# A change to a kernel

A Trainium2 kernel in raw Bass. Each change is traced through the code before it is run; then its result is given, and at the end why.

## The inputs

From the reference program:

~~~python
kernel_name = 'mk_conv_preact_d2_conv_nhwc64_85dc10'
_drawn_inputs = setup_inputs
def setup_inputs(seed: int = 0):
    np.random.seed(seed)
    _w = jnp.asarray
    def _rec_inputs():
        import jax
        import jax.numpy as jnp
        _gk = jax.random.key(seed)
        x = -0.000125 + 0.9999 * jax.random.normal(jax.random.fold_in(_gk, 1), (8, 256, 256, 64), jnp.float32)
        return x
    x = _rec_inputs()
    def _L0_conv_setup():
        import jax, jax.numpy as jnp
        import numpy as np
        MODES = 16
        DIMS = 2
        WIDTH = 64
        key = jax.random.key(seed)
        k1, k2, k3, k4 = jax.random.split(key, 4)
        scale = 1.0 / (np.sqrt(2.0) * WIDTH * WIDTH)
        bound = np.sqrt(1.0 / WIDTH)
        x = jax.random.normal(k1, (8, 256, 256, WIDTH), dtype=jnp.float32)
        conv = scale * jax.random.normal(k2, (2, MODES, MODES, WIDTH, WIDTH), dtype=jnp.float32)
        skip_kernel = jax.random.uniform(k3, (WIDTH, WIDTH), minval=-bound, maxval=bound, dtype=jnp.float32)
        skip_bias = jax.random.uniform(k4, (WIDTH,), minval=-bound, maxval=bound, dtype=jnp.float32)
        return {'x': x, 'conv': conv, 'skip_kernel': skip_kernel, 'skip_bias': skip_bias}
    _L0_conv_all = _L0_conv_setup()
    _L0_conv_in = {k: v for k, v in _L0_conv_all.items() if k in ('conv', 'skip_kernel', 'skip_bias', )}
    del _L0_conv_all
    def _L1_conv_setup():
        import jax, jax.numpy as jnp
        import numpy as np
        def _complex_matmul_2d(a, w):
            wr, wi = (w[..., 0], w[..., 1])
            ar, ai = (jnp.real(a), jnp.imag(a))
            out_r = jnp.einsum('bixy,ioxy->boxy', ar, wr) - jnp.einsum('bixy,ioxy->boxy', ai, wi)
            out_i = jnp.einsum('bixy,ioxy->boxy', ai, wr) + jnp.einsum('bixy,ioxy->boxy', ar, wi)
            return out_r + 1j * out_i
        key = jax.random.key(seed)
        ks = jax.random.split(key, 5)
        B, M, N, C, NM = (16, 256, 256, 64, 32)
        x = jax.random.normal(ks[0], (B, M, N, C), dtype=jnp.float32)
        fw_scale = 1.0 / (C * C) ** 0.5 * 0.5
        fw1 = jax.random.normal(ks[1], (C, C, NM, NM, 2), dtype=jnp.float32) * fw_scale
        fw2 = jax.random.normal(ks[2], (C, C, NM, NM, 2), dtype=jnp.float32) * fw_scale
        W = jax.random.normal(ks[3], (C, C), dtype=jnp.float32) * (1.0 / C ** 0.5)
        b = jnp.zeros((C,), dtype=jnp.float32)
        return {'x': x, 'fw1': fw1, 'fw2': fw2, 'W': W, 'b': b}
    _L1_conv_all = _L1_conv_setup()
    _L1_conv_in = {k: v for k, v in _L1_conv_all.items() if k in ('fw1', 'fw2', 'W', 'b', )}
    del _L1_conv_all
    return {
        "x": x,
        "L0_conv_conv": _L0_conv_in["conv"],
        "L0_conv_skip_kernel": _L0_conv_in["skip_kernel"],
        "L0_conv_skip_bias": _L0_conv_in["skip_bias"],
        "L1_conv_fw1": _L1_conv_in["fw1"],
        "L1_conv_fw2": _L1_conv_in["fw2"],
        "L1_conv_W": _L1_conv_in["W"],
        "L1_conv_b": _L1_conv_in["b"],
    }
def setup_inputs(seed=0):
    import zlib
    import numpy as np
    out = dict(_drawn_inputs(seed))
    spreads = {'L1_conv_b': (0.0, 0.1)}
    factors = {'L0_conv_conv': 200.0, 'L1_conv_fw1': 200.0, 'L1_conv_fw2': 200.0, 'L1_conv_W': 200.0}
    for name, (base, spread) in spreads.items():
        noise = np.random.default_rng([zlib.crc32(name.encode()), seed]).standard_normal(out[name].shape)
        drawn = base * np.exp(spread * noise) if base else spread * noise
        out[name] = jnp.asarray(drawn.astype(out[name].dtype))
    for name, factor in factors.items():
        out[name] = (out[name] * factor).astype(out[name].dtype)
    return out
~~~

## The kernel

This version passes the check below. Parts that the changes do not touch are left out, as marked.

~~~python
from contextlib import ExitStack
import numpy as np
import concourse.bass as bass
from concourse import mybir
F32 = mybir.dt.float32
F16 = mybir.dt.float16
ALU = mybir.AluOpType
ACT = mybir.ActivationFunctionType
AX = mybir.AxisListType
N = 256
C = 64
P = 128
HALVES = N // P
K0 = 16
K1 = 32
EPS = 1e-5
CW = 16
# ... lines 18 to 24 stand in the diff
    def sb(self, name, shape, dt=F32):
        return self.stack.enter_context(self.nc.sbuf_tensor(name, shape, dt))
    def ps(self, name, shape, dt=F32):
        return self.stack.enter_context(self.nc.psum_tensor(name, shape, dt))
    def sem(self, name):
        return self.stack.enter_context(self.nc.semaphore(name))
    def __enter__(self):
        return self
    def __exit__(self, *e):
        return self.stack.__exit__(*e)
def load_constants(nc, pairs):
    with Memory(nc) as m:
        landed = m.sem("constants_landed")
        with nc.Block() as block:
            @block.sync
            def _(sp):
                for dst, src in pairs:
                    sp.dma_start(dst, src).then_inc(landed, 16)
                sp.wait_ge(landed, 16 * len(pairs))
def pass_1(nc, B, x, modes_x, gram, rows_dft, cols_dft, eye):
    with Memory(nc) as m:
        stage = [[m.sb(f"stage{s}_{i}", [P, CW, C]) for i in range(QUADS)] for s in range(2)]
        parts = [m.sb(f"parts{s}", [P, QUADS, CW, 2 * C], F16) for s in range(2)]
        rows = [m.sb(f"rows{i}", [P, C, P]) for i in range(2)]
        turned = m.sb("rows_turned", [P, P, C])
        modes = m.sb("modes", [P, K1 // 2, 2 * K1])
        row_ps = [m.ps(f"row_ps{i}", [P, ROW_W, C]) for i in range(2)]
        gram_ps = m.ps("gram_ps", [P, 512])
        turn_ps = [m.ps(f"turn_ps{i}", [P, TURN_C, P]) for i in range(2)]
        mode_ps = [m.ps(f"mode_ps{i}", [P, K1 // 4, 2 * K1]) for i in range(2)]
        landed = [[m.sem(f"stage_landed{s}_{i}") for i in range(QUADS)] for s in range(2)]
# ... lines 56 to 72 left out
        def images(eng, image):
            image(0, 0, False, False)
            with eng.Fori(0, (B - 2) // 2) as n:
# ... lines 76 to 79 left out
        def _(sp):
            with sp.Fori(0, B) as b:
                for t in range(STEPS):
                    for i in range(QUADS):
                        hh, blk = divmod(i, 2)
                        sp.wait_ge(low, (b * STEPS + t) * QUADS + i + 1)
                        sp.dma_start(
                            stage[t % 2][i][:, :, :],
                            x[bass.ds(b, 1), hh * P:(hh + 1) * P, blk * P + t * CW:blk * P + (t + 1) * CW, :]
                            .rearrange("o h w c -> h (o w) c")).then_inc(landed[t % 2][i], 16)
# ... lines 90 to 92 left out
        def _(act):
            def split(b, t, i):
                act.wait_ge(landed[t % 2][i], 16 * (b * (STEPS // 2) + t // 2 + 1))
                if i == 0:
                    act.wait_ge(parts_used, b * STEPS + t + 1)
                nc.scalar.activation(parts[t % 2][:, i, :, 0:C], stage[t % 2][i][:, :, :], ACT.Copy).then_inc(high, 1)
            def take_rows(b, parity, t, lag):
# ... lines 100 to 103 left out
                nc.scalar.activation(rows[parity][:, :, j:j + ROW_W], row_ps[0][:, :, :].rearrange("p w c -> p c w"),
                                     ACT.Copy).then_inc(rows_taken[0], 1)
            def take_turn(b, s):
# ... lines 107 to 110 left out
                nc.scalar.activation(turned[:, :, c:c + TURN_C], turn_ps[0][:, :, :].rearrange("p c n -> p n c"),
                                     ACT.Copy).then_inc(turn_taken[0], 1)
            def take_modes(b):
                act.wait_ge(modes_ready, 2 * b + 2)
                act.wait_ge(modes_stored, 32 * b + 1)
                nc.scalar.activation(modes[:, 0:K1 // 4, :], mode_ps[0][:, :, :], ACT.Copy,
                                     scale=1 / 256).then_inc(modes_taken, 1)
            def store_modes(b, last):
                act.wait_ge(modes_taken, 2 * b + 4)
                for q in range(2):
                    dst = modes_x[b:b + 1] if last else modes_x[bass.ds(b, 1), :, :, :, :]
# ... lines 122 to 143 left out
            act.sem_inc(modes_stored, 1)
# ... lines 145 to 153 left out
        def _(dve):
            dve.sem_inc(low, 2 * QUADS)
            dve.sem_inc(gram_taken, 1)
            dve.sem_inc(modes_taken, 2)
            for i in range(2):
                dve.sem_inc(rows_taken[i], 1)
                dve.sem_inc(turn_taken[i], 1)
            dve.sem_inc(parts_used, 2)
            dve.sem_inc(modes_ready, 1)
# ... lines 163 to 167 left out
            def take_rows(b, parity, t, lag):
# ... lines 169 to 172 left out
                nc.vector.tensor_copy(rows[parity][:, :, j:j + ROW_W],
# ... lines 174 to 181 left out
            def take_gram(b):
                dve.wait_ge(parts_used, (b + 1) * STEPS + 2)
                nc.vector.tensor_copy(gram[:, bass.ds(b, 1), :].rearrange("p o c -> p (o c)"),
# ... lines 185 to 218 left out
        def _(pe):
# ... lines 220 to 247 left out
            def turn(b, parity, s):
# ... lines 249 to 251 left out
                for i in range(2):
                    pe.wait_ge(turn_taken[i], b * TURN_STEPS + s + 1)
                    for c in range(TURN_C):
                        last = nc.tensor.transpose(turn_ps[i][:, c, :],
                                                   rows[parity][:, (2 * s + i) * TURN_C + c, :], eye[:, :])
                    last.then_inc(turn_ready, 1)
            def columns(b, s):
# ... lines 259 to 261 left out
                for kp in range(s * KP_STEP, (s + 1) * KP_STEP):
                    i, j = divmod(kp, KP // 2)
# ... lines 264 to 266 left out
                    for blk in range(2):
                        for ri in range(2):
                            at = blk * C + ri * K1 + 2 * kp
                            last = nc.tensor.matmul(mode_ps[i][:, j, :],
                                                    turned[:, at:at + 2, :].rearrange("p k c -> p (k c)"),
# ... lines 272 to 274 left out
                        last.then_inc(modes_ready, 1)
            def image(b, parity, lag, last):
                for t in range(STEPS):
                    for half in range(2):
                        row_products(b, t, half)
                        gram_products(b, t, half)
                        s = 2 * t + half
                        if lag and s < TURN_STEPS:
                            turn(b - 1, 1 - parity, s)
                        elif lag:
                            columns(b - 1, s - TURN_STEPS)
            pe.sem_inc(turn_ready, 2 * TURN_STEPS)
            images(pe, image)
            for s in range(TURN_STEPS):
                turn(B - 1, 1, s)
            for s in range(HALF_STEPS - TURN_STEPS):
# ... lines 291 to 298 stand in the diff
    MB = 32
    XB = 8
    xm = x1_modes
    with Memory(nc) as m:
        products = m.sb("products", [P, B, C])
        scratch = m.sb("scratch", [P, B, C])
        sums = m.sb("sums", [P, 2, B])
        means = m.sb("means", [P, 2, B])
        var = m.sb("var", [P, B])
        std = m.sb("std", [P, B])
        rstd = m.sb("rstd", [P, B])
        shift = m.sb("shift", [P, B])
        A = m.sb("A", [P, B, C])
        const = m.sb("const", [C, B])
        mixed_in = m.sb("mixed_in", [P, MODES, 2, B])
        weights = [fw_first[:, :, :, :].rearrange("p o x y -> p (o x y)")[:, i * MC * C:(i + 1) * MC * C]
                   .rearrange("p (m o) -> p m o", o=C) for i in range(2)]
        S = m.sb("S", [C, 2, K0, B, K0])
# ... lines 317 to 322 left out
        zeros = m.sb("zeros", [B * (K1 - K0), (ROWS - COS_0) * C], F16)
        ps_products = m.ps("ps_products", [P, 512])
        ps_small = m.ps("ps_small", [P, 512])
        ps_mix = [m.ps(f"ps_mix{i}", [P, 512]) for i in range(2)]
        ps_apply = [m.ps(f"ps_apply{i}", [P, 512]) for i in range(2)]
        ps_plane = [m.ps(f"ps_plane{i}", [P, XB, C]) for i in range(2)]
        modes_landed = m.sem("modes_landed")
        fw_landed = m.sem("fw_first_landed")
# ... lines 331 to 355 left out
        zeroed = m.sem("plane_zeroed")
        zeros_stored = m.sem("zeros_stored")
# ... lines 358 to 362 left out
        BANKS = MODES // MB
        PIECES = 4 * B
        def piece(t):
            b, q = divmod(t, 4)
            return xm[0:C, b, :, :, :].rearrange("c x r y -> c (x r y)")[:, q * 512:(q + 1) * 512]
        def pieces_of(bank):
            return range(bank * PIECES // BANKS, (bank + 1) * PIECES // BANKS)
        def plane_slots(t):
            plane, q = divmod(t, K0 // XB)
            return [plane_parts[:, plane, part, q * XB:(q + 1) * XB, :] for part in range(2)]
        @block.sync
        def _(sp):
            for b in range(B):
                sp.dma_start(xm[0:C, b, :, :, :], modes_x[b]).then_inc(modes_landed, 16)
                sp.dma_start(xm[C:, b, 0:K0, :, :], modes_x[b, :, 0:K0]).then_inc(modes_landed, 16)
            for k in range(MODES // MC):
                if k >= 2:
                    sp.wait_ge(mix_ready, (k - 1) * MC // MB)
                for r in range(2):
                    sp.dma_start(
                        weights[k % 2][r * C:(r + 1) * C, :, :],
                        w["conv"][r].rearrange("x y i o -> i (x y) o")[:, k * MC:(k + 1) * MC, :],
# ... lines 385 to 391 stand in the diff
                    for part in range(2):
                        sp.dma_start(planes_d[:, part, g, 0:K0, row:row + K0 - first, :].rearrange("b y k c -> b y (k c)"),
                                     plane_parts[:, plane, part, first:, :].rearrange("p k c -> p (k c)"),
                                     ).then_inc(planes_stored, 16)
            for b in range(B):
                sp.wait_ge(x1_ready[b % 2], b // 2 + 1)
                sp.dma_start(xm[C:2 * C, b, :, :, :], xm[0:C, b, :, :, :]).then_inc(x1_copied, 16)
            sp.wait_ge(x1_copied, 16 * B)
            sp.wait_ge(planes_stored, 16 * 8)
            sp.wait_ge(fw_landed, 32)
        @block.gpsimd
        def _(pool):
            nc.gpsimd.memset(zeros[:, :], 0.0).then_inc(zeroed, 1)
            pool.wait_ge(zeroed, 1)
            for d, other in ((slice(0, C), 1), (slice(C, P), 0)):
                nc.gpsimd.memset(apply[d, :, :, :, other], 0.0).then_inc(zeroed, 1)
            pool.wait_ge(zeroed, 3)
            for part in range(2):
                for g in range(2):
                    pool.dma_start(planes_d[:, part, g, K0:K1, COS_0:ROWS, :].rearrange("b y k c -> b y (k c)"),
                                   zeros[:, :]).then_inc(zeros_stored, 16)
# ... lines 413 to 416 left out
            pool.wait_ge(zeros_stored, 16 * 4)
        @block.scalar
        def _(act):
            for n in range(2):
                act.wait_ge(var_ready, n + 1)
                nc.scalar.activation(std[0:P >> n, :], var[0:P >> n, :], ACT.Sqrt).then_inc(std_ready, 1)
                if n == 1:
                    act.wait_ge(centered, 1)
                    for b in range(1, B, 2):
                        v = xm[0:C, b, :, :, :].rearrange("p x r y -> p (x r y)")
                        nc.scalar.activation(v, v, ACT.Copy, scale=rstd[0:C, b:b + 1]).then_inc(x1_ready[1], 1)
                    break
                def high(t):
                    nc.scalar.activation(xm_parts[t % 2][:, 0, :], piece(t), ACT.Copy, scale=1 / 16).then_inc(xm_high, 1)
# ... lines 431 to 433 left out
                for t in range(PIECES):
                    act.wait_ge(U_ready, t + 1)
                    nc.scalar.activation(piece(t), ps_apply[t % 2][0:C, :], ACT.Copy).then_inc(U_taken, 1)
                    if t + 2 < PIECES:
                        high(t + 2)
                for t in range(6):
# ... lines 440 to 442 left out
                    for dst in (plane_slots(t)[0], planes[t % 2][:, :, :]):
                        nc.scalar.activation(dst, ps_plane[t % 2][0:B * K0, :, :], ACT.Copy).then_inc(plane_taken, 1)
        @block.vector
        def _(dve):
            count = [0]
            def step(ins):
# ... lines 449 to 451 left out
            def norm(n, rows):
                dve.wait_ge(means_ready, n + 1)
                step(nc.vector.tensor_copy(means[0:rows, :, :].rearrange("p s b -> p (s b)"), ps_small[0:rows, 0:2 * B]))
                step(nc.vector.tensor_tensor(var[0:rows, :], means[0:rows, 0, :], means[0:rows, 0, :], ALU.mult))
                step(nc.vector.tensor_tensor(var[0:rows, :], means[0:rows, 1, :], var[0:rows, :], ALU.subtract))
                nc.vector.tensor_scalar(var[0:rows, :], var[0:rows, :], 0.0, EPS, ALU.max, ALU.add).then_inc(var_ready, 1)
                dve.wait_ge(std_ready, n + 1)
                step(nc.vector.reciprocal(rstd[0:rows, :], std[0:rows, :]))
                step(nc.vector.tensor_tensor(std[0:rows, :], rstd[0:rows, :], rstd[0:rows, :], ALU.mult))
                step(nc.vector.tensor_tensor(std[0:rows, :], std[0:rows, :], var[0:rows, :], ALU.mult))
                step(nc.vector.tensor_scalar(std[0:rows, :], std[0:rows, :], -0.5, 1.5, ALU.mult, ALU.add))
                step(nc.vector.tensor_tensor(rstd[0:rows, :], rstd[0:rows, :], std[0:rows, :], ALU.mult))
                nc.vector.scalar_tensor_tensor(out=shift[0:rows, :], in0=means[0:rows, 0, :], scalar=-1.0,
                                               in1=rstd[0:rows, :], op0=ALU.mult, op1=ALU.mult).then_inc(shift_ready, 1)
                dve.wait_ge(shift_ready, n + 1)
            dve.wait_ge(products_ready, 1)
            step(nc.vector.tensor_copy(products[:, :, :].rearrange("p b c -> p (b c)"), ps_products[:, 0:B * C]))
            for b in range(B):
                ins = nc.vector.tensor_tensor(scratch[:, b, :], products[:, b, :], w["eye_twice"][:, :], ALU.mult)
            step(ins)
            step(nc.vector.tensor_reduce(sums[:, 1, :], scratch[:, :, :], AX.X, ALU.add))
            step(nc.vector.tensor_scalar(sums[:, 1, :], sums[:, 1, :], 1 / N / N, None, ALU.mult))
# ... lines 474 to 476 left out
            for b in range(B):
                ins = nc.vector.scalar_tensor_tensor(out=A[:, b, :], in0=w["skip"][:, :], scalar=rstd[:, b:b + 1],
                                                     in1=w["eye_twice"][:, :], op0=ALU.mult, op1=ALU.add)
            ins.then_inc(A_ready, 1)
            for b in range(B):
                for d in range(2):
                    rows = slice(d * C, (d + 1) * C)
                    for r in range(2):
                        src = xm[rows, b, 0:K0, r if d == 0 else 1 - r, 0:K0]
                        dst = mixed_in[rows, :, r, b].rearrange("p (x y) -> p x y", x=K0)
                        nc.vector.tensor_scalar(dst, src, rstd[rows, b:b + 1], -1.0 if (d, r) == (1, 0) else 1.0,
                                                ALU.mult, ALU.mult)
            dve.wait_ge(const_ready, 1)
            step(nc.vector.tensor_scalar(const[:, :], ps_small[0:C, 64:64 + B], w["skip_bias"][:, 0:1], float(N),
                                         ALU.add, ALU.mult))
            for d in range(2):
                rows = slice(d * C, (d + 1) * C)
                ins = nc.vector.scalar_tensor_tensor(out=mixed_in[rows, 0, d, :], in0=shift[rows, :], scalar=float(N),
                                                     in1=mixed_in[rows, 0, d, :], op0=ALU.mult, op1=ALU.add)
                step(ins)
            dve.sem_inc(input_ready, 1)
            halves = [slice(0, C), slice(C, P)]
            for j, d in enumerate(halves):
                ins = nc.vector.tensor_scalar(apply[d, :, 0, :, j], A[d, :, :], 16.0, None, ALU.mult)
            step(ins)
# ... lines 502 to 508 left out
            for t in range(BANKS):
# ... lines 510 to 522 left out
            dve.wait_ge(mix_taken, BANKS)
            step(nc.vector.tensor_tensor(S[:, 0, 0, :, 0], S[:, 0, 0, :, 0], const[:, :], ALU.add))
            dve.sem_inc(S_ready, 1)
            def flat(t):
                return t[:, :, :, :, :].rearrange("p r x b y -> p (r x b y)")
            step(nc.vector.tensor_copy(S_weighted[:, :, :, :, 0], S[:, :, :, :, 0]))
            step(nc.vector.tensor_scalar(flat(S_real), flat(S_weighted), 0.5, None, ALU.mult))
            nc.vector.tensor_copy(S_real[:, 0, 0, :, 0], S[:, 0, 0, :, 0])
            step(nc.vector.memset(S_real[:, 1, 0, :, 0], 0.0))
            dve.wait_ge(U_taken, 4 * B)
            for b in range(B):
                for r in range(2):
                    ins = nc.vector.tensor_tensor(xm[0:C, b, 0:K0, r, 0:K0], xm[0:C, b, 0:K0, r, 0:K0],
                                                  S_real[:, r, :, b, :], ALU.add)
            step(ins)
            for b in range(B):
                for r in range(2):
                    ins = nc.vector.scalar_tensor_tensor(out=S_real[:, r, :, b, :], in0=xm[0:C, b, 0:K0, r, 0:K0],
                                                         scalar=2.0, in1=S_real[:, r, :, b, :], op0=ALU.mult,
                                                         op1=ALU.subtract)
            step(ins)
            step(nc.vector.tensor_tensor(flat(S_real), flat(S_real), flat(S_weighted), ALU.mult))
            step(nc.vector.tensor_reduce(cross_sum[:, :], S_real[:, :, :, :, :].rearrange("p r x b y -> p b (r x) y"),
                                         AX.XY, ALU.add))
            dve.wait_ge(square_ready, 1)
            step(nc.vector.tensor_tensor(cross_sum[:, :], cross_sum[:, :], ps_small[0:C, 128:128 + B], ALU.add))
# ... lines 549 to 558 left out
        def _(pe):
# ... lines 560 to 586 left out
            for t in range(BANKS):
# ... lines 588 to 592 left out
                for j in range(MB):
                    mode = t * MB + j
                    last = nc.tensor.matmul(ps_mix[t % 2][0:C, j * 2 * B:(j + 1) * 2 * B],
                                            weights[k % 2][:, mode % MC, :],
# ... lines 597 to 608 left out
            last.then_inc(square_ready, 1)
            pe.wait_ge(S_ready, 1)
            for t in range(6):
                plane, q = divmod(t, K0 // XB)
                if t >= 2:
                    pe.wait_ge(plane_taken, 2 * (t - 1))
                r, eye = ((0, "eye"), (1, "eye"), (0, "minus_eye"))[plane]
                for x in range(XB):
                    last = nc.tensor.matmul(ps_plane[t % 2][0:B * K0, x, :],
                                            S[:, r, q * XB + x, :, :].rearrange("c b y -> c (b y)"), w[eye][0:C, 0:C],
                                            start=True, stop=True)
                last.then_inc(plane_ready, 1)
            pe.wait_ge(sums_ready, 3)
            nc.tensor.matmul(ps_small[0:C, 0:2 * B], w["pair_mean"][0:C, 0:C], sums[0:C, :, :].rearrange("p s b -> p (s b)"),
                             start=True, stop=True).then_inc(means_ready, 1)
def mixing_1(nc, B, x1_modes, fw, fw_first, mixed):
# ... lines 625 to 636 stand in the diff
        placed = m.sem("placed")
# ... lines 638 to 742 stand in the diff
    STEP = 3
    STEPS = 2 * Q // STEP
    LOADS = 4
    STORES = 11
    with Memory(nc) as m:
        raw = [m.sb(f"raw{i}", [P, 2, 2, Q, C, 2]) for i in range(2)]
        T = [m.sb(f"T{f}", [P, Q, 2, C]) for f in range(2)]
        GH = [m.sb(f"GH{i}", [P, Q, 2, 2, C]) for i in range(2)]
        turned = [m.sb(f"turned{i}", [P, STEP, P]) for i in range(2)]
        out = [m.sb(f"project_out{i}", [P, 2, 2, 2, Q, C], F16) for i in range(2)]
        ps_turn = [m.ps(f"ps_turn{i}", [P, STEP, P]) for i in range(2)]
        ps_out = [m.ps(f"ps_out{i}", [P, STEP, 2, C]) for i in range(4)]
        cleared = m.sem("raw_cleared")
        landed = [m.sem(f"raw_landed{i}") for i in range(2)]
        combined = m.sem("combined")
        summed = m.sem("summed")
# ... lines 759 to 763 left out
        stored = [m.sem(f"planes_stored{i}") for i in range(2)]
        block = m.stack.enter_context(nc.Block())
        def out_slots(b, s):
            h, q = divmod(s * STEP, Q)
            return [out[b % 2][:, h, part, :, q:q + STEP, :] for part in range(2)]
        @block.sync
        def _(sp):
            def load(b):
                v = raw[b % 2]
                for f in range(2):
                    src = mixed[f, b].rearrange("r x y q w -> (x y) r (q w)")
                    sp.dma_start(v[:, f, :, 0:Q - 1, :, :].rearrange("p r k o w -> p r (k o w)"),
                                 src[0:P]).then_inc(landed[b % 2], 16)
                    sp.dma_start(v[0:K1, f, :, Q - 1, :, :].rearrange("p r o w -> p r (o w)"),
                                 src[P:, :, 0:2 * C]).then_inc(landed[b % 2], 16)
            for b in range(min(B, 2)):
                sp.wait_ge(cleared, b + 1)
                load(b)
            for b in range(B):
                if b + 2 < B:
                    sp.wait_ge(combined, 4 * (b + 1))
                    load(b + 2)
# ... lines 786 to 798 left out
                for rows, src in stores:
                    sp.dma_start(rows, src).then_inc(stored[b % 2], 16)
            for i in range(min(B, 2)):
                sp.wait_ge(stored[i], 16 * STORES * ((B - i + 1) // 2))
        @block.vector
        def _(dve):
            def combine(b):
                dve.wait_ge(landed[b % 2], 16 * LOADS * (b // 2 + 1))
# ... lines 807 to 843 left out
        def _(pe):
            def turn(n):
                b, s = divmod(n, STEPS)
# ... lines 847 to 850 left out
                for j in range(STEP):
                    h, q = divmod(s * STEP + j, Q)
# ... lines 853 to 872 left out
        def _(act):
            def take_turn(n):
# ... lines 875 to 877 left out
                nc.scalar.activation(turned[n % 2][:, :, :], ps_turn[n % 2][:, :, :], ACT.Copy).then_inc(turn_taken, 1)
            take_turn(0)
            for n in range(B * STEPS):
                b, s = divmod(n, STEPS)
                if n + 1 < B * STEPS:
                    take_turn(n + 1)
                if b >= 2 and s == 0:
                    act.wait_ge(stored[b % 2], 16 * STORES * (b // 2))
                act.wait_ge(out_ready, n + 1)
                nc.scalar.activation(out_slots(b, s)[0], ps_out[n % 4][:, :, :, :].rearrange("p j g c -> p g j c"),
                                     ACT.Copy, scale=PROJECT_SCALE).then_inc(out_high, 1)
# ... lines 889 to 891 left out
ROWS = ROWS_1 + 2 * K0 - 1
# ... lines 893 to 900 left out
UW = 8
# ... lines 902 to 907 left out
GC = 4
GROUPS_2 = C // GC
LAST_TABLES = ("eye", "waves_w", "waves_h1", "waves_h0")
TURN_GROUPS = 2
PARTS_2 = GROUPS_2 // TURN_GROUPS
TILE_SHAPE = [P, WB // UW, C, UW]
def pass_2(nc, B, x, y, apply, planes, w):
    with Memory(nc) as m:
# ... lines 916 to 924 left out
        ps_col = [m.ps(f"ps_col{i}", [P, WB // UW, GC, UW]) for i in range(2)]
        ps_turn = [m.ps(f"ps_xt{i}", [P, UW // 2, P]) for i in range(2)]
        ps_y = [m.ps(f"ps_y{i}", [P, C, UW]) for i in range(2)]
        ps_wave = [m.ps(f"ps_wave{i}", [P, C, UW]) for i in range(2)]
# ... lines 929 to 946 left out
        def group_of(u):
            t, g = divmod(u, UB)
# ... lines 949 to 952 left out
        def _(sp):
            def load(b, ch):
                wq, hh = chunk_at(ch)
                sp.wait_ge(turn_ready, (b * CHUNKS + ch + 1) * UNITS)
                sp.dma_start(x_in[ch % X_SLOTS][:, :, :],
                             x[bass.ds(b, 1), hh * P:(hh + 1) * P, wq * W2:(wq + 1) * W2, :]
                             .rearrange("o h w c -> h (o w) c")).then_inc(x_landed[ch % X_SLOTS], 16)
            def load_planes(b):
                v = planes[bass.ds(b, 1)].rearrange("o q g y k c -> (o q g y) k c")
# ... lines 962 to 973 left out
            def image(b, last):
                for ch in range(CHUNKS):
                    wq, hh = chunk_at(ch)
                    sp.wait_ge(y_done, b * U + (ch + 1) * UNITS + 2)
                    sp.dma_start(y[bass.ds(b, 1), hh * P:(hh + 1) * P, wq * W2:(wq + 1) * W2, :]
                                 .rearrange("o h w c -> h (o w) c"),
                                 y_out[ch % Y_SLOTS][:, :, :]).then_inc(y_stored[ch % Y_SLOTS], 16)
                    if ch + X_SLOTS < CHUNKS:
                        load(b, ch + X_SLOTS)
                    elif not last:
                        load(b + 1, ch + X_SLOTS - CHUNKS)
# ... lines 985 to 990 left out
            for i in range(Y_SLOTS):
                sp.sem_inc(y_stored[i], 1)
            sp.sem_inc(planes_turned, 1)
            load_planes(0)
            for n in range(X_SLOTS):
                load(0, n)
            fill_tiles(0, 0)
            with sp.Fori(0, B - 1) as b:
# ... lines 999 to 1007 left out
        def _(pool):
            pool.wait_ge(planes_turned, 1)
            for b in range(B):
# ... lines 1011 to 1013 left out
                for n in range(PARTS_2):
                    part = slice(n * TURN_GROUPS * GC, (n + 1) * TURN_GROUPS * GC)
                    nc.gpsimd.tensor_copy(by_channel[:, part, AGAIN:],
                                          D[:, COS_1 + 1:SIN_1, part].rearrange("p k c -> p c k"))
                    nc.gpsimd.tensor_copy(by_channel[:, part, 0:ROWS],
                                          D[:, :, part].rearrange("p k c -> p c k")).then_inc(planes_turned, 1)
        @block.scalar
        def _(act):
            def columns(b, t, g):
                act.wait_ge(col_ready, group_number(b, t, g) + 1)
                nc.scalar.activation(columns_of(high_tile[t], g), column_bank(g), ACT.Copy, scale=1 / 16).then_inc(col_high, 1)
            def split(b, u):
                act.wait_ge(turn_ready, b * U + u + 1 + X_SLOTS * UNITS)
                act.wait_ge(y_ready, b * U + u + 1)
                nc.scalar.activation(turned[u % 2][:, 0, :, :], ps_turn[u % 2][:, :, :], ACT.Copy).then_inc(turn_high, 1)
# ... lines 1029 to 1044 left out
            act.sem_inc(relu_ready, 2)
# ... lines 1046 to 1048 left out
            with act.Fori(0, B - 1) as b:
# ... lines 1050 to 1052 left out
        def _(dve):
            dve.sem_inc(col_taken, 2)
            dve.sem_inc(turn_split, 2)
            dve.sem_inc(y_done, 2)
# ... lines 1057 to 1066 left out
            def image(b, last):
                for u in range(U):
# ... lines 1069 to 1072 left out
                    ch, j = divmod(u, UNITS)
# ... lines 1074 to 1090 left out
            with dve.Fori(0, B - 1) as b:
# ... lines 1092 to 1094 left out
        def _(pe):
            pe.sem_inc(turn_ready, X_SLOTS * UNITS)
            pe.sem_inc(y_ready, 2)
            def turn(b, u):
                ch, j = divmod(u, UNITS)
# ... lines 1100 to 1102 left out
                for k in range(UW // 2):
                    at = j * UW + 2 * k
                    last = nc.tensor.transpose(ps_turn[u % 2][:, k, :], x_in[ch % X_SLOTS][:, at:at + 2, :]
# ... lines 1106 to 1116 left out
            def image(b, last):
                for u in range(U):
                    ch, j = divmod(u, UNITS)
# ... lines 1120 to 1130 left out
                    for q, v in enumerate((high, low)):
                        mm = nc.tensor.matmul(ps_wave[u % 2][:, :, :], w["waves_h1"][:, hh, q, :], v,
                                              start=(q == 0), stop=(q == 1))
                    mm.then_inc(wave_ready, 1)
# ... lines 1135 to 1143 left out
                    for k in range(UW // 2):
                        for n, (p, q) in enumerate(((0, 0), (0, 1), (1, 0))):
                            mm = nc.tensor.matmul(
                                ps_y[u % 2][:, :, 2 * k:2 * k + 2], turned[u % 2][:, p, k, :],
                                apply[:, bass.ds(b, 1), q, :, :].rearrange("p o c w -> p (o c) w"),
                                start=False, stop=(n == 2 and k == UW // 2 - 1))
                    mm.then_inc(y_ready, 1)
# ... lines 1151 to 1153 left out
            with pe.Fori(0, B - 1) as b:
                image(b, False)
            image(B - 1, True)
def dft_constants():
# ... lines 1158 to 1176 left out
    rows = parts(np.concatenate([np.cos(a), -np.sin(a[1:])], 0))
    high, low = rows[:, :, 0], rows[:, :, 1]
    e = np.zeros((P, HALVES, 2, P), np.float16)
# ... lines 1180 to 1194 left out
def prepare(nc, w):
    with Memory(nc) as m:
# ... lines 1197 to 1199 left out
        def _(dve):
            project, re, im = w["project"], slice(0, C), slice(C, 2 * C)
# ... lines 1202 to 1204 left out
            for h, rows, cols in ((0, re, re), (0, im, im), (1, im, re)):
                nc.vector.tensor_tensor(project[rows, h, cols], w["W"][rows, :], w["eye"][rows, rows],
# ... lines 1207 to 1209 left out
def two_fourier_layers(nc, x, conv, skip_kernel, skip_bias, fw1, fw2, W, bias, y, tables):
    B = x.shape[0]
    scratch = {}
    for name, shape, dt in (("modes_x", (B, C, K1, 2, K1), F32), ("planes", (B, 2, 2, K1, ROWS, C), F16),
                            ("mixed", (2, B, 2, K1 // 8 + 1, K1, 8, 2 * C), F32)):
        scratch[name] = nc.dram_tensor(name, shape, dt, kind="Internal").ap()
    with Memory(nc) as m:
# ... lines 1217 to 1219 left out
        first = early.enter_context(Memory(nc))
        for name, t in tables.items():
            if name not in LAST_TABLES:
                w[name] = first.sb(f"c_{name}", list(t.shape), t.dtype)
        loads = [(w[name][:], tables[name]) for name in tables]
        for name, shape in (("skip", [P, C]), ("W", [P, C]), ("project", [P, 2, 2 * C]), ("skip_bias", [C, 1]),
                            ("bias", [1, C]), ("bias_n", [1, C])):
            w[name] = first.sb(f"w_{name}", shape)
        for d in range(2):
            loads.append((w["skip"][d * C:(d + 1) * C, :], skip_kernel))
            loads.append((w["W"][d * C:(d + 1) * C, :], W))
        loads.append((w["skip_bias"][:, :], skip_bias.unsqueeze(1)))
        loads.append((w["bias"][:, :], bias.unsqueeze(0)))
        w["conv"] = conv
        load_constants(nc, loads)
        prepare(nc, w)
        gram = first.sb("gram", [P, B, 2 * C])
# ... lines 1237 to 1243 stand in the diff
        early.close()
        pass_2(nc, B, x, y, apply, scratch["planes"], w)
def kernel(x, L0_conv_conv, L0_conv_skip_kernel, L0_conv_skip_bias, L1_conv_fw1, L1_conv_fw2, L1_conv_W, L1_conv_b):
    import concourse.bacc as bacc
    from concourse.bass_utils import run_bass_kernel_spmd
    nc = bacc.Bacc("TRN2", target_bir_lowering=False, num_devices=1)
    given = {"x": x, "conv": L0_conv_conv, "skip_kernel": L0_conv_skip_kernel, "skip_bias": L0_conv_skip_bias,
             "fw1": L1_conv_fw1, "fw2": L1_conv_fw2, "W": L1_conv_W, "b": L1_conv_b}
    arrays = {}
    def take(name, a, kind="ExternalInput"):
        a = np.ascontiguousarray(a)
        arrays[name] = a
        return nc.dram_tensor(name, a.shape, mybir.dt.from_np(a.dtype), kind=kind).ap()
    args = [take(f"in_{name}", a) for name, a in given.items()]
    tables = {name: take(f"table_{name}", a) for name, a in dft_constants().items()}
    y = nc.dram_tensor("out_y", np.shape(x), F32, kind="ExternalOutput").ap()
    two_fourier_layers(nc, *args, y, tables)
    return run_bass_kernel_spmd(nc, [arrays], core_ids=[0]).results[0]["out_y"]
~~~

## The check

Each version is built for the chip and then run in the instruction-level simulator with its race detector on. The run must end, and the outputs must be finite and agree with the reference within bounds. A version can fail by a data race, a semaphore race, a deadlock, NaN or inf, wrong values, a read of memory that it has not written, or a refusal by the build. The simulator fills memory that was never written with NaN and refuses most reads of bytes that still belong to an earlier tile.

## Change 1, to the kernel above

~~~diff
--- before.py
+++ after.py
@@ -18,7 +18,8 @@
 QUADS = 4
 ROW_W = 8
 TURN_C = 4
-KC = 2
+KC = 4
+OH = C // 2
 class Memory:
     def __init__(self, nc):
         self.nc, self.stack = nc, ExitStack()
@@ -291,8 +292,8 @@
                 columns(B - 1, s)
 def fw_slot(weights, f):
     return weights[f * C:(f + 1) * C, :, :, :].rearrange("i o x y -> i o (x y)")
-def fw_chunk(fw, at):
-    return fw.rearrange("i o x y r -> i o (x y r)")[:, :, bass.ds(at, KC * 2 * K1)]
+def fw_chunk(fw, at, part):
+    return fw.rearrange("i o x y r -> i o (x y r)")[:, part * OH:(part + 1) * OH, at:at + KC * 2 * K1]
 def norm_0(nc, B, gram, apply, modes_x, planes_d, x1_modes, fw, fw_first, w):
     MODES = K0 * K0
     MC = 64
@@ -385,7 +386,7 @@
                     ).then_inc(weights_landed[k % 2], 16)
             sp.wait_ge(mix_ready, BANKS)
             for f in range(2):
-                sp.dma_start(fw_slot(fw_first, f), fw_chunk(fw[f], 0)).then_inc(fw_landed, 16)
+                sp.dma_start(fw_slot(fw_first, f), fw_chunk(fw[f], 0, 0)).then_inc(fw_landed, 16)
             for g in range(2):
                 for first, row, plane in ((0, COS_0, g), (1, SIN_0, g + 1)):
                     sp.wait_ge(plane_split, 2 * (plane + 1))
@@ -625,12 +626,16 @@
     SL = 2
     MG = K1 // 4
     R = 2 * 2 * B
+    PASSES = C // OH
+    CHUNK_STEPS = PASSES * KC
+    BANKS = 4
+    TURN = 8
     with Memory(nc) as m:
-        weights = [fw_first] + [m.sb(f"fw{i}", [P, C, KC, 2 * K1]) for i in range(1, SL)]
-        blocks = [m.sb(f"blocks{i}", [P, 2, B, 2, K1]) for i in range(2)]
-        out = [m.sb(f"mix_out{i}", [P, MG, 2 * C]) for i in range(2)]
-        zeros = m.sb("mix_zeros", [2 * B, K1 * 2 * C])
-        ps = [[m.ps(f"mix_ps{i}{h}", [P, MG // 2, 2 * C]) for h in range(2)] for i in range(2)]
+        weights = [fw_first] + [m.sb(f"fw{i}", [P, OH, KC, 2 * K1]) for i in range(1, SL)]
+        blocks = [m.sb(f"blocks{i}", [P, 2, B, 2, K1]) for i in range(KC)]
+        out = [m.sb(f"mix_out{i}", [P, MG, KC, 2 * C]) for i in range(2)]
+        zeros = m.sb("mix_zeros", [2 * B, K1 // 2 * 2 * C])
+        ps = [m.ps(f"mix_ps{i}", [P, MG, 2 * OH]) for i in range(BANKS)]
         landed = [m.sem(f"fw_landed{i}") for i in range(SL)]
         zeroed = m.sem("zeroed")
         zeros_stored = m.sem("mix_zeros_stored")
@@ -638,105 +643,127 @@
         ready = m.sem("mix1_ready")
         taken_low = m.sem("mix1_taken_low")
         taken_high = m.sem("mix1_taken_high")
-        stored = [m.sem(f"mix1_stored{i}") for i in range(2)]
+        stored_0 = [m.sem(f"mix1_stored_0{i}") for i in range(2)]
+        stored_1 = [m.sem(f"mix1_stored_1{i}") for i in range(2)]
         block = m.stack.enter_context(nc.Block())
-        TURN = 8
-        AHEAD = SL * KC
-        assert TURN // KC % SL == 0
+        CHUNKS_1 = K1 // KC
+        LOADS = CHUNKS_1 * PASSES
         @block.sync
         def _(sp):
-            def load(t, i):
-                at = sp.snap((t * (TURN // KC) + i) * (KC * 2 * K1))
-                sp.wait_ge(ready, t * TURN + (i + 1) * KC)
+            def load(n):
+                chunk, part = divmod(n, PASSES)
+                if n >= SL:
+                    sp.wait_ge(ready, (n - SL + 1) * KC)
                 for f in range(2):
-                    sp.dma_start(fw_slot(weights[i % SL], f), fw_chunk(fw[f], at)).then_inc(landed[i % SL], 16)
+                    sp.dma_start(fw_slot(weights[n % SL], f), fw_chunk(fw[f], chunk * KC * 2 * K1, part)
+                                 ).then_inc(landed[n % SL], 16)
+            def store(chunk):
+                sp.wait_ge(taken_low, (chunk + 1) * CHUNK_STEPS + BANKS)
+                sp.wait_ge(taken_high, (chunk + 1) * CHUNK_STEPS + BANKS)
+                k, q = divmod(chunk * KC, TURN)
+                for j in range(4):
+                    sp.dma_start(mixed[0, :, :, k, j * MG:(j + 1) * MG, q:q + KC, :].rearrange("b r y q w -> (b r) y (q w)"),
+                                 out[chunk % 2][32 * j:32 * j + R // 2, :, :, :].rearrange("p y q w -> p y (q w)"),
+                                 ).then_inc(stored_0[chunk % 2], 16)
             sp.sem_inc(landed[0], 32)
-            with sp.Fori(0, K1 // TURN - 1) as t:
-                for i in range(TURN // KC):
-                    load(t, i + 1)
-            for i in range(TURN // KC - 1):
-                at = (K1 - TURN + (i + 1) * KC) * 2 * K1
-                sp.wait_ge(ready, K1 - TURN + (i + 2) * KC)
-                for f in range(2):
-                    slot = (i + 1) % SL
-                    sp.dma_start(fw_slot(weights[slot], f), fw_chunk(fw[f], at)).then_inc(landed[slot], 16)
+            for n in range(1, SL):
+                load(n)
+            for chunk in range(CHUNKS_1):
+                for n in range(chunk * PASSES + SL, (chunk + 1) * PASSES + SL):
+                    if n < LOADS:
+                        load(n)
+                store(chunk)
+            for i in range(2):
+                sp.wait_ge(stored_0[i], 64 * (CHUNKS_1 // 2) + 1)
         @block.gpsimd
         def _(pool):
-            for i in range(2):
+            for i in range(KC):
                 nc.gpsimd.memset(blocks[i][:, :, :, :, :], 0.0).then_inc(zeroed, 1)
             nc.gpsimd.memset(zeros[:, :], 0.0).then_inc(zeroed, 1)
-            pool.wait_ge(zeroed, 3)
+            pool.wait_ge(zeroed, KC + 1)
             for f, x in ((0, K1 // TURN), (1, 0)):
-                pool.dma_start(mixed[f, :, :, x, :, 0, :].rearrange("b r y w -> (b r) y w"),
-                               zeros[:, :].rearrange("p (y w) -> p y w", w=2 * C)).then_inc(zeros_stored, 16)
-            with pool.Fori(0, K1 // TURN) as t:
-                for i in range(TURN):
-                    pool.wait_ge(ready, t * TURN + i + 1 + AHEAD - 2)
-                    for f in range(2):
-                        rows = slice(f * C, (f + 1) * C)
-                        nc.gpsimd.tensor_copy(blocks[i % 2][rows, f, :, :, :].rearrange("p b r y -> p b (r y)"),
-                                              x1_modes[rows, :, bass.ds(t * TURN + i, 1), :, :]
-                                              .rearrange("p b o r y -> p b (o r y)")).then_inc(placed, 1)
-            pool.wait_ge(zeros_stored, 32)
+                for y in (0, K1 // 2):
+                    pool.dma_start(mixed[f, :, :, x, y:y + K1 // 2, 0, :].rearrange("b r y w -> (b r) y w"),
+                                   zeros[:, :].rearrange("p (y w) -> p y w", w=2 * C)).then_inc(zeros_stored, 16)
+            for x in range(K1):
+                if x >= KC:
+                    pool.wait_ge(ready, x // KC * CHUNK_STEPS - KC + x % KC + 1)
+                for f in range(2):
+                    rows = slice(f * C, (f + 1) * C)
+                    nc.gpsimd.tensor_copy(blocks[x % KC][rows, f, :, :, :].rearrange("p b r y -> p b (r y)"),
+                                          x1_modes[rows, :, x, :, :].rearrange("p b r y -> p b (r y)")).then_inc(placed, 1)
+            pool.wait_ge(zeros_stored, 64)
         @block.tensor
         def _(pe):
-            pe.sem_inc(ready, AHEAD)
             with pe.Fori(0, K1 // TURN) as t:
-                for i in range(TURN):
-                    if i % KC == 0:
-                        chunk = i // KC
-                        pe.wait_ge(landed[chunk % SL], 32 * (t * (TURN // AHEAD) + chunk // SL + 1))
-                    pe.wait_ge(placed, 2 * (t * TURN + i + 1))
-                    pe.wait_ge(taken_low, t * TURN + i + 1)
-                    pe.wait_ge(taken_high, t * TURN + i + 1)
-                    for h in range(2):
-                        for g in range(h * MG // 2, (h + 1) * MG // 2):
-                            for j in range(4):
-                                y = MG * j + g
-                                last = nc.tensor.matmul(
-                                    ps[i % 2][h][32 * j:32 * j + R, g % (MG // 2), :],
-                                    blocks[i % 2][:, :, :, :, y].rearrange("p f b r -> p (f b r)"),
-                                    weights[i // KC % SL][:, :, i % KC, 2 * y:2 * y + 2],
-                                    start=True, stop=True, tile_position=(0, 32 * j))
-                    last.then_inc(ready, 1)
+                for i in range(TURN // KC):
+                    for part in range(PASSES):
+                        n = i * PASSES + part
+                        pe.wait_ge(landed[n % SL], 32 * (t * (TURN // KC * PASSES // SL) + n // SL + 1))
+                        for k in range(KC):
+                            step = n * KC + k
+                            if part == 0:
+                                pe.wait_ge(placed, 2 * (t * TURN + i * KC + k + 1))
+                            pe.wait_ge(taken_low, t * (TURN * PASSES) + step + 1)
+                            pe.wait_ge(taken_high, t * (TURN * PASSES) + step + 1)
+                            for g in range(MG):
+                                for j in range(4):
+                                    y = MG * j + g
+                                    last = nc.tensor.matmul(
+                                        ps[step % BANKS][32 * j:32 * j + R, g, :],
+                                        blocks[k][:, :, :, :, y].rearrange("p f b r -> p (f b r)"),
+                                        weights[n % SL][:, :, k, 2 * y:2 * y + 2],
+                                        start=True, stop=True, tile_position=(0, 32 * j))
+                            last.then_inc(ready, 1)
         def quadrants():
             return [slice(32 * j, 32 * j + R) for j in range(4)] if R < 32 else [slice(0, P)]
         @block.scalar
         def _(act):
-            act.sem_inc(taken_low, 2)
+            act.sem_inc(taken_low, BANKS)
             for i in range(2):
-                act.sem_inc(stored[i], 1)
+                act.sem_inc(stored_0[i], 1)
             with act.Fori(0, K1 // TURN) as t:
-                for i in range(TURN):
-                    x = t * TURN + i
-                    act.wait_ge(ready, x + 1 + AHEAD)
-                    act.wait_ge(stored[i % 2], t * (128 * TURN // 2) + 128 * (i // 2) + 1)
-                    for rows in quadrants():
-                        last = nc.scalar.activation(out[i % 2][rows, 0:MG // 2, :], ps[i % 2][0][rows, :, :], ACT.Copy)
-                    last.then_inc(taken_low, 1)
-                    act.wait_ge(taken_low, x + 3)
-                    act.wait_ge(taken_high, x + 3)
-                    for f in range(2):
-                        k, q = (t, i) if f == 0 else (K1 // TURN - (i > 0) - t, -i % TURN)
-                        for j in range(4):
-                            act.dma_start(
-                                mixed[f].rearrange("b r x y q w -> (b r) x y q w")
-                                [:, bass.ds(k, 1), j * MG:(j + 1) * MG, q, :].rearrange("p o y w -> p (o y) w"),
-                                out[i % 2][32 * j + f * R // 2:32 * j + (f + 1) * R // 2, :, :],
-                                ).then_inc(stored[i % 2], 16)
+                for i in range(TURN // KC):
+                    act.wait_ge(stored_0[i], 64 * t + 1)
+                    act.wait_ge(stored_1[i], 64 * KC * t + 1)
+                    for part in range(PASSES):
+                        for k in range(KC):
+                            step = (i * PASSES + part) * KC + k
+                            act.wait_ge(ready, t * (TURN * PASSES) + step + 1)
+                            for rows in quadrants():
+                                last = nc.scalar.activation(out[i][rows, 0:MG // 2, k, part * 2 * OH:(part + 1) * 2 * OH],
+                                                            ps[step % BANKS][rows, 0:MG // 2, :], ACT.Copy)
+                            last.then_inc(taken_low, 1)
+                            if part < PASSES - 1:
+                                continue
+                            act.wait_ge(taken_low, t * (TURN * PASSES) + step + 1 + BANKS)
+                            act.wait_ge(taken_high, t * (TURN * PASSES) + step + 1 + BANKS)
+                            x = i * KC + k
+                            at, q = K1 // TURN - (x > 0) - t, -x % TURN
+                            for j in range(4):
+                                act.dma_start(
+                                    mixed[1].rearrange("b r x y q w -> (b r) x y q w")
+                                    [:, bass.ds(at, 1), j * MG:(j + 1) * MG, q, :].rearrange("p o y w -> p (o y) w"),
+                                    out[i][32 * j + R // 2:32 * j + R, :, k, :]).then_inc(stored_1[i], 16)
             for i in range(2):
-                act.wait_ge(stored[i], 128 * (K1 // 2) + 1)
+                act.wait_ge(stored_1[i], 64 * KC * (K1 // TURN) + 1)
         @block.vector
         def _(dve):
-            dve.sem_inc(taken_high, 2)
+            dve.sem_inc(taken_high, BANKS)
+            for i in range(2):
+                dve.sem_inc(stored_1[i], 1)
             with dve.Fori(0, K1 // TURN) as t:
-                for i in range(TURN):
-                    x = t * TURN + i
-                    dve.wait_ge(ready, x + 1 + AHEAD)
-                    dve.wait_ge(stored[i % 2], t * (128 * TURN // 2) + 128 * (i // 2) + 1)
-                    for rows in quadrants():
-                        last = nc.vector.tensor_copy(out[i % 2][rows, MG // 2:, :], ps[i % 2][1][rows, :, :])
-                    last.then_inc(taken_high, 1)
+                for i in range(TURN // KC):
+                    dve.wait_ge(stored_0[i], 64 * t + 1)
+                    dve.wait_ge(stored_1[i], 64 * KC * t + 1)
+                    for part in range(PASSES):
+                        for k in range(KC):
+                            step = (i * PASSES + part) * KC + k
+                            dve.wait_ge(ready, t * (TURN * PASSES) + step + 1)
+                            for rows in quadrants():
+                                last = nc.vector.tensor_copy(out[i][rows, MG // 2:, k, part * 2 * OH:(part + 1) * 2 * OH],
+                                                             ps[step % BANKS][rows, MG // 2:, :])
+                            last.then_inc(taken_high, 1)
 PROJECT_SCALE = 1.0 / (N * float(np.sqrt(np.float32(N * (N // 2 + 1)))))
 def project_1(nc, B, mixed, planes_d, w):
     Q = K1 // 4 + 1
@@ -1237,7 +1264,7 @@
         pass_1(nc, B, x, scratch["modes_x"], gram, w["rows_dft"], w["cols_dft"], w["eye"])
         with Memory(nc) as mm:
             x1_modes = mm.sb("x1_modes", [P, B, K1, 2, K1])
-            fw_first = mm.sb("fw_first", [P, C, KC, 2 * K1])
+            fw_first = mm.sb("fw_first", [P, OH, KC, 2 * K1])
             norm_0(nc, B, gram, apply, scratch["modes_x"], scratch["planes"], x1_modes, (fw1, fw2), fw_first, w)
             mixing_1(nc, B, x1_modes, (fw1, fw2), fw_first, scratch["mixed"])
         project_1(nc, B, scratch["mixed"], scratch["planes"], w)
~~~

### Trace

1. Hunks in order.
- Constants: `KC` goes from 2 to 4, and `OH = 32` is new.
- `fw_chunk` takes `part`, slices `o` to 32 channels and uses a static slice of `KC * 2 * K1` = 256 elements. The first load in `norm_0` passes part 0.
- `mixing_1` buffers: `weights` [128,32,4,64], four `blocks`, `out` [128,8,4,128] twice, `zeros` halved, `ps` four tiles [128,8,64]. `stored` splits into `stored_0` and `stored_1`.
- Sync: static `load(n)` and `store(chunk)`. It uses `ready`, `landed`, `taken_low`, `taken_high`, `stored_0`.
- Pool: five memsets, four zero DMAs, a static loop over `x`.
- PE, ACT, DVE: loops over (t, i, part, k). ACT and DVE now both read `ps[step % BANKS]`. ACT stores f=1.
- `fw_first` becomes [128,32,4,64].

2. Constants, with B = 8: MG = 8, R = 32, PASSES = 2, CHUNK_STEPS = 8, BANKS = 4, TURN = 8, CHUNKS_1 = 8, LOADS = 16. There are 16 steps per trip and 4 trips, so 64 global steps s = 16t + step.

3. Space. `fw_first` is 32·4·64·4 = 32768 bytes per partition, the same as 64·2·64·4. In `norm_0`, `weights` views it as two pieces of `MC * C` = 4096 elements, and 8192 elements are present.
- The printed tiles in KiB: `x1_modes` 64, two weight slots 64, `blocks` 4×4 = 16, `out` 2×16 = 32, `zeros` 8. That makes 184.
- Before the change: 64 + 64 + 8 + 8 + 16 = 160, so the growth is 24 KiB.
- `gram` adds 4 KiB. The tables and `apply` have shapes in lines left out, so the total cannot be formed. A refusal for space is possible but not shown.
- PSUM: each `ps` tile is 8·64·4 = 2048 bytes per partition, the size of one bank, and four are needed.

4. Weight loads. `fw_slot` gives [64,32,256] and `fw_chunk` gives [64,32,256], so the shapes agree. The last `at` is 7·256 = 1792, ending at 2048 = 32·32·2, which is in range.
- `load(n)` for n ≥ 2 waits `ready >= (n-1)*4`. Slot n%2 was last read by steps 4(n−2) to 4(n−1)−1, and `ready` reaches 4(n−1) when those complete. For n = 2 that is 4, and for n = 15 it is 56.
- PE waits `landed[n%2] >= 32*(2t + n//2 + 1)`. At t=0, n=0 that is 32, met by `sp.sem_inc(landed[0], 32)`, with the data covered by `sp.wait_ge(fw_landed, 32)` in `norm_0`. At n=1 it is 32, from `load(1)`. At t=3, n=3 it is 256, eight loads of slot 1.
- The next load of a slot waits on `ready` from matmuls that follow PE's wait, so two loads never share a count.

5. `blocks`. Pool rewrites `blocks[x % 4]` after `ready >= x//4*8 - 4 + x%4 + 1`. For x=4 that is 5. The last reader of `blocks[0]` in chunk 0 is part 1, k=0, step 4, which makes `ready` 5. For x=31 it is 56, and step 55 is chunk 6, part 1, k=3. PE waits `placed >= 2*(x+1)` at part 0. The off-diagonal zeros are written by the memsets, covered by `pool.wait_ge(zeroed, KC + 1)`. The counts hold.

6. PSUM reuse by PE. PE at step s waits `taken_low >= s+1` and `taken_high >= s+1`, both seeded with 4. So s−3 evacuations are done, covering step s−4, the previous user of bank s%4. For s=4 that is 5, meaning step 0 taken by both engines. Each matmul writes 32 partitions × 64 columns with `start=True, stop=True`. The moving operand is [128,32,2] = 64 columns, which matches `ps[..][32j:32j+32, g, :]`. Write after read is closed by those two waits.

7. PSUM reads. Do ACT and DVE meet in one bank?
- Before, ACT read `ps[i % 2][0]` and DVE read `ps[i % 2][1]`. Each was [128,4,128] fp32 = 2048 bytes, so they were separate tiles of one bank each.
- Now ACT reads `ps[step % BANKS][rows, 0:MG // 2, :]` and DVE reads `ps[step % BANKS][rows, MG // 2:, :]`. These are bytes 0–1023 and 1024–2047 of the same tile, which is a single bank's worth.
- `quadrants()` returns `[slice(0, P)]` because R = 32 is not below 32, so both reads cover all four quadrants.
- At s=0, ACT passes `stored_0[0] >= 1`, `stored_1[0] >= 1` and `ready >= 1`. DVE passes the same three waits. The seeds come at the head of each engine's stream.
- ACT's `wait_ge(taken_high, ...)` comes after its activation, and only for part 1. It orders the DMA, not the read. DVE never waits on `taken_low`.
- One increment of `ready` therefore releases both readers, and nothing orders one behind the other.
- The Trainium skill, PSUM — Partial Sum Buffer, states that two engines on the same bank and quadrant at once raise a collision. That includes a ScalarE read against a VectorE read at disjoint columns, and it calls for guarding by bank and not by address.
- The finding is an unordered same-bank access on step 0, repeated on all 64 steps.

8. `out` reuse. ACT and DVE write disjoint `g` ranges of SBUF.
- `store(chunk)` waits both taken counts ≥ (chunk+1)·8 + 4, which is 12 for chunk 0, all eight steps. It adds 64 to `stored_0[chunk%2]`.
- At t=1, `stored_0[i] >= 65` and `stored_1[i] >= 257`. The latter is 4 k × 4 DMAs × 16 = 256 plus the seed. No later store is issued before those waits pass.
- The final waits are 64·4+1 = 257 and 64·4·4+1 = 1025, and both are reached.
- Sync order is `load(2)`, `load(3)`, `store(0)`, needing `ready` 4, then 8, then taken 12. PE reaches step 7 on loads 0 and 1 alone, so no cycle forms.

9. Layout of `mixed`. The last axis was (o, w) over 128. It is now part·64 + (o_local, w) = 2·(32·part + o_local) + w, the same index.
- f=0 store: `divmod(chunk*4, 8)` gives (0,0), (0,4), up to (3,4). The shapes are [16,8,512] on both sides.
- f=1 store: x=0 gives `at` = 4−t, q=0, and x=1 gives 3−t, q=7, as in the formula that stood there.
- The zero DMAs cover (f=0, x=4, q=0) and (f=1, x=0, q=0) in two halves of 16 `y`, [16,16,128] each. No store writes those, and 4·16 = 64 matches the wait.

10. Weighing. The semaphore counts, indices and layouts in steps 4 to 6, 8 and 9 close. An SBUF refusal from step 3 would come first, but the printed lines do not show it. The missing order between the ACT and DVE reads of one PSUM bank in step 7 holds on every schedule from the first step of `mixing_1`. The forecast is a data race reported as a PSUM bank conflict on `mix_ps0`.

Verdict before the run: it fails with a data race (chance of passing: 10 in 100).

### Result

The version failed with a data race.

~~~text
PsumBankConflict: PSUM bank conflict (core 0): Activation READ(mix_ps0) and the earlier DVE READ(mix_ps0) both use PSUM bank 0, partitions 0-31, and nothing orders them: the earlier instruction is DVE instruction #630 and engine Activation is only synchronized with DVE instructions through #629.
Prior Instruction I-7682 : DVE TensorCopy wait:S[mix1_ready]>=R[DVE_tmp_7679] out=[dt.float32@mix_out0_set+2048:[[4096, 128], [512, 4], [1, 64]]] in=[dt.float32@mix_ps0_set+256:[[512, 128], [1, 256]]]  update:S[mix1_taken_high]++1
Current Instruction I-7394 : ACT Activation wait:S[mix1_ready]>=R[Activation_tmp_7391] out=[dt.float32@mix_out0_set:[[4096, 128], [512, 4], [1, 64]]] in=[dt.float32@mix_ps0_set:[[512, 128], [1, 256]], 0, 1, 0] func=ActivationFunctionType.Copy  update:S[mix1_taken_low]++1
~~~

## Trying a fix

Step 7 of the trace found this: `mix_ps0` is `ps[0]`, and ACT's I-7394 has no order behind DVE's I-7682, instruction #630. A repair must order each step's two reads; a DVE wait on ACT's `taken_low` does so and keeps the four banks.

~~~diff
--- before.py
+++ after.py
@@ -761,4 +761,5 @@
                             step = (i * PASSES + part) * KC + k
                             dve.wait_ge(ready, t * (TURN * PASSES) + step + 1)
+                            dve.wait_ge(taken_low, t * (TURN * PASSES) + step + 1 + BANKS)
                             for rows in quadrants():
                                 last = nc.vector.tensor_copy(out[i][rows, MG // 2:, k, part * 2 * OH:(part + 1) * 2 * OH],
~~~

With the seed of 4, `taken_low` reaches s+5 when ACT finishes step s, so DVE reads that bank afterwards. ACT returns to the bank at s+4, behind PE's wait on `taken_high`. ACT's own wait on `taken_high` follows its read, so no cycle forms. The main risk is a second fault hidden in the new stores or loads, though their counts close. Chance of passing: 88 in 100.

The patched version passed the check.

The run confirms the order: the patched version passed in the simulator with its race detector on, and was not run on a chip. The patch cures the fault, and all four banks and the two-pass layout stay. It gives up the overlap of the two copies within one step; they can still work on different steps. DVE's `ready` wait is now implied by the new one. Ordering each step's two reads is not the only repair: giving each step to one engine, with the counts redone, should also mend it.

## Why change 1 failed

The rule is in the Trainium skill, PSUM — Partial Sum Buffer: two engines must not access one bank and quadrant together, even for two reads of disjoint columns. Before the change `ps[i % 2][0]` and `ps[i % 2][1]` were separate bank-sized tiles, one for each reader. That page reports an error status and mostly wrong read data on trn2, so on a chip the outputs could be wrong as well (not run).

The trace in hindsight. Step 7 decided it, naming the right pair, tile and cause. Step 3 left the SBUF total open because shapes were left out; the build accepted the kernel, since the simulator ran it as far as the race, so that doubt is settled. Step 4 relied on `norm_0` ending, with its `sp.wait_ge(fw_landed, 32)`, before `mixing_1` begins; the patched version leaves that as it was, with the `blocks` waits of step 5 and the layout of step 9, and passed. The trace named no second fault, and the run showed none.

To carry over. When a change merges or reshapes PSUM tiles that ScalarE and VectorE both evacuate, count bytes per partition and check whether the two reads fall in one bank and quadrant. Disjoint columns do not separate them, so look for separate banks or quadrants, or a wait of one reader on the other's completion.
